# A change to a kernel

A Trainium2 kernel in raw Bass. Each change is traced through the code before it is run; then its result is given, and at the end why.

## The inputs

From the reference program:

~~~python
kernel_name = 'mk_xattn_seq_d2_seqx_r4_f3f353'
~~~

The reference program's inputs, by name, type and shape:

~~~text
x: float32 [8, 100, 512]
ctx_2048: float32 [8, 361, 512]
L0_xattn_w_q: float32 [512, 512]
L0_xattn_w_k: float32 [512, 512]
L0_xattn_w_v: float32 [512, 512]
L0_xattn_w_o: float32 [512, 512]
L0_xattn_alpha: float32 []
L1_xattn_ln1_scale: float32 [512]
L1_xattn_ln1_offset: float32 [512]
L1_xattn_wq1: float32 [512, 2048]
L1_xattn_bq1: float32 [2048]
L1_xattn_wk1: float32 [512, 2048]
L1_xattn_bk1: float32 [2048]
L1_xattn_wv1: float32 [512, 2048]
L1_xattn_bv1: float32 [2048]
L1_xattn_wo1: float32 [2048, 512]
L1_xattn_bo1: float32 [512]
L1_xattn_bias_k1: float32 [1, 1, 16, 128]
L1_xattn_bias_v1: float32 [1, 1, 16, 128]
L1_xattn_ln2_scale: float32 [512]
L1_xattn_ln2_offset: float32 [512]
L1_xattn_wq2: float32 [512, 2048]
L1_xattn_bq2: float32 [2048]
L1_xattn_wk2: float32 [512, 2048]
L1_xattn_bk2: float32 [2048]
L1_xattn_wv2: float32 [512, 2048]
L1_xattn_bv2: float32 [2048]
L1_xattn_wo2: float32 [2048, 512]
L1_xattn_bo2: float32 [512]
L1_xattn_bias_k2: float32 [1, 1, 16, 128]
L1_xattn_bias_v2: float32 [1, 1, 16, 128]
L1_xattn_ln_mlp_scale: float32 [512]
L1_xattn_ln_mlp_offset: float32 [512]
L1_xattn_w_fc1: float32 [512, 2048]
L1_xattn_b_fc1: float32 [2048]
L1_xattn_w_fc2: float32 [2048, 512]
L1_xattn_b_fc2: float32 [512]
~~~

## The kernel

This version passes the check below. Parts that the changes do not touch are left out, as marked.

~~~python
from contextlib import ExitStack
import numpy as np
import concourse.bass as bass
from concourse import mybir
F32 = mybir.dt.float32
F32R = mybir.dt.float32r
ACT = mybir.ActivationFunctionType
ALU = mybir.AluOpType
AX_X = mybir.AxisListType.X
P = 128
B, L, D = 8, 100, 512
S = 361
T = S + 1
H = 16
DC = D // P
HALVES = 2
TURNS = HALVES
NB = B // HALVES
# ... lines 19 to 22 left out
LAYERS = 2
FB = 16
# ... lines 25 to 32 left out
BLOCKS = [(j * BLK, min(BLK, H * L - j * BLK)) for j in range(-(-H * L // BLK))]
UNITS = [(0, 1), (2, 3), (4, 5), (6, 7), (8, 9), (10, 11, 12)]
WIDE = 350
PT_STEP = BLK + 1
STEPS = [(k, b) for k in range(len(UNITS)) for b in range(NB)]
LATE = (2, 4)
ASIDE = (7, 12, 15)
PIECES = {
    "start": "q0 q1 k0 q2 k1 k2",
    (0, 0, "a"): "q3", (0, 1, "a"): "k3", (0, 1, "b"): "q4", (0, 2, "a"): "k4",
    (1, 1, "a"): "v0", (1, 1, "b"): "v1", (1, 2, "a"): "q5 o0", (1, 2, "b"): "q6 k5", (1, 3, "a"): "o1 k6",
    (2, 0, "b"): "q7 v2 v3 o2 k7 v4", (2, 1, "a"): "o3", (2, 1, "m"): "q8", (2, 1, "b"): "o4",
    (2, 2, "a"): "k8", (2, 2, "b"): "q9", (2, 3, "a"): "k9",
    (3, 1, "a"): "v5", (3, 1, "b"): "v6", (3, 2, "a"): "q10 o5", (3, 2, "b"): "q11 k10", (3, 3, "a"): "o6 k11",
    (4, 0, "b"): "q12 v7 v8 o7 k12 v9", (4, 1, "a"): "o8", (4, 1, "m"): "q13", (4, 1, "b"): "o9",
    (4, 2, "a"): "k13", (4, 2, "b"): "q14", (4, 3, "a"): "k14",
    (5, 0, "b"): "q15 v10 o10 k15",
    "end": "v11 v12 v13 o11 v14 o12 v15 o13 o14 o15",
}
PLACES = ["start"] + [(k, b, place) for k, b in STEPS for place in "amb"] + ["end"]
KINDS = "qkvo"
def pieces(place):
    return [(word[0], int(word[1:])) for word in PIECES.get(place, "").split()]
ORDER = [piece for place in PLACES for piece in pieces(place)]
W_AT = {piece: i for i, piece in enumerate(ORDER)}
OUTPUTS = {"q": 1, "k": DC, "v": 1, "o": DC}
R_AT = {piece: sum(OUTPUTS[kind] for kind, _ in ORDER[:i]) for i, piece in enumerate(ORDER)}
R_LAYER = sum(OUTPUTS[kind] for kind, _ in ORDER)
W_LAYER = len(ORDER)
# ... lines 62 to 67 stand in the diff
T_AT = {at: i for i, at in enumerate(TURNED)}
S_AT = {at: i for i, at in enumerate(SCORED)}
S_LAYER = len(S_AT)
PARTS = [2 if len(unit) == 2 else DC for unit in UNITS]
U_AT = {(k, b): sum(PARTS[kk] for kk, _ in STEPS[:i]) for i, (k, b) in enumerate(STEPS)}
U_LAYER = sum(PARTS[k] for k, _ in STEPS)
UNIT_OF = [next(k for k, unit in enumerate(UNITS) if sum(BLOCKS[unit[-1]]) >= (h + 1) * L) for h in range(H)]
def build(nc, xT_d, ctxT_d, ctx_d, l0w_d, alpha_d, head_w_d, cols_d, rows_d, norm_d, mlp_w_d, mlp_b_d, out_d):
    s0_d = nc.dram_tensor("s0_scratch", (H * N,), F32).ap()
    diff_d = nc.dram_tensor("diff_scratch", (LAYERS * H, P), F32).ap()
    dv_d = nc.dram_tensor("dv_scratch", (2, LAYERS * H * P), F32).ap()
    with ExitStack() as ctx:
        def sb(name, shape, dt=F32, stack=ctx):
            return stack.enter_context(nc.sbuf_tensor(name, shape, dt))
        def split(name, shape, stack=ctx):
            return sb(name + "_hi", shape, F32R, stack), sb(name + "_lo", shape, F32R, stack)
        def sem(name):
            return ctx.enter_context(nc.semaphore(name))
        ident = sb("ident", [P, P])
        mean_w = sb("mean_w", [P, P])
        zero_col = sb("zero_col", [P, 1])
        eps_col = sb("eps_col", [P, 1])
        alpha_col = sb("alpha_col", [P, 1])
        flag = sb("flag", [P, 1])
        unused = sb("unused", [P, 1])
        stats = sb("stats", [P, 2, 4])
        norm_p = sb("norm_p", [P, DC, 3])
        cols = sb("cols", [P, 4, LAYERS * H])
        mlp_b = sb("mlp_b", [P, FB])
        k_dot = sb("k_dot", [P, LAYERS * H])
        s0_bias = sb("s0_bias", [H, LAYERS])
        w0_hi, w0_lo = split("w0", [P, DC, LAYERS * H])
# ... lines 100 to 103 left out
        r_hi = sb("ctx_rows_hi", [P, NB * 3, D], F32R)
# ... lines 105 to 108 left out
        r_lo = sb("ctx_rows_lo", [P, NB * 3, D], F32R)
# ... lines 110 to 113 left out
        with ExitStack() as single:
# ... lines 115 to 117 left out
            with ExitStack() as batches:
# ... lines 119 to 123 left out
                w0 = sb("w0", [P, DC, LAYERS * H], F32, batches)
# ... lines 125 to 127 left out
            rows_both = sb("rows_both", [LAYERS * H, 2, 2, P], F32, single)
            diff = sb("diff", [LAYERS * H, 2, P], F32, single)
            dv_hi, dv_lo = split("dv", [LAYERS * H, P], single)
# ... lines 131 to 142 left out
        with ExitStack() as layer_start:
            s0_rows = sb("s0_rows", [H, N], F32, layer_start)
# ... lines 145 to 159 left out
        alpha_ld, cols_ld, mlp_b_ld = sems("alpha_ld cols_ld mlp_b_ld")
# ... lines 161 to 170 left out
        rows_ld, diff_s, diff_out, kw_s, kw_sum, w0_hi_s, w0_s, kdot_s, kdot_done, b0_mm, b0_s = sems(
            "rows_ld diff_s diff_out kw_s kw_sum w0_hi_s w0_s kdot_s kdot_done b0_mm b0_s")
# ... lines 173 to 209 left out
            f0, f1 = BLOCKS[UNITS[k][0]][0], sum(BLOCKS[UNITS[k][-1]])
            turn = min(f1, (f0 // RING + 1) * RING)
            return [(0, turn - f0, ring(f0, turn - f0))] + [(turn - f0, f1 - f0, ring(turn, f1 - turn))] * (f1 > turn)
        def pt_columns(k, x):
            f0, rows = BLOCKS[UNITS[k][x]]
            start = f0 - BLOCKS[UNITS[k][0]][0]
            return slice(start, start + rows)
        def x_is(half, blocks):
            return half * (LAYERS + 1) + (blocks + 1)
        def later_out(j, turn, m):
            n = (0, DC, 2 * DC)[j + turn] + m
            return n, bank[1 + n % 3][:, 0:N]
        def norm_at(half, l):
            return half * 6 + l * 2
        block = ctx.enter_context(nc.Block())
        @block.sync
        def _(sp):
            def load_ctx_columns(use, b):
                sp.dma_start(c_in[:, :, b * T:(b + 1) * T], ctxT_d[use % TURNS * NB + b]).then_inc(ct_ld[b], 16)
            def load_ctx_rows(use, b):
                rows = ctx_d[use % TURNS * NB + b].rearrange("(t p) d -> p t d", p=CH)
                sp.dma_start(r_in[0:CH, 3 * b:3 * b + 3, :], rows).then_inc(cr_ld[b], 16)
            def load_stage(use, src):
                sp.dma_start(stage[use % STAGES][:, :], src).then_inc(stage_ld[use % STAGES], 16)
            def load_key_weights(i):
                wait(sp, kw_s, i - KEYS + 1)
# ... lines 236 to 260 stand in the diff
                sp.wait_ge(ls_mm, b + 1)
                load_ctx_columns(1, b)
# ... lines 263 to 273 stand in the diff
                wait(sp, stage_free, ph * W_LAYER + i - STAGES + 1)
                load_stage(ph * W_LAYER + i, head_w_d[((ph % LAYERS) * H + h) * 4 + KINDS.index(kind)])
            def load_bias_rows(ph, pair):
                if pair >= 2:
                    sp.wait_ge(y_mm, ph * R_LAYER + R_AT["v", 2 * pair - 3] + 1)
                elif ph > 0:
                    sp.wait_ge(y_mm, ph * R_LAYER)
                else:
                    sp.wait_ge(rows_clear, 2)
                    sp.wait_ge(dv_out, 32)
                at = ((ph % LAYERS) * H + 2 * pair) * P
                for row, part in ((0, 0), (32, 0), (64, 1)):
                    sp.dma_start(dv3[row:row + 1, pair % 2, :].bitcast(F32), dv_d[part:part + 1, at:at + 2 * P])\
                      .then_inc(dv_ld[pair % 2], 16)
            def load_norm(half, l):
                sp.wait_ge(x_ready, x_is(half, l))
                sp.dma_start(norm_p[:, :, :], norm_d[l]).then_inc(norm_ld, 16)
            for half in range(HALVES):
                for l in range(LAYERS):
                    ph = half * LAYERS + l
                    early = WBUFS + STAGES
                    if l == 0:
                        for i in range(early):
                            load_weights(ph, i)
                    load_norm(half, l)
                    sp.wait_ge(s0_row, ph + 1)
                    wait(sp, s_col, ph * S_LAYER)
                    sp.dma_start(s0_d.rearrange("(h n) -> h n", n=N), s0_rows[:, :]).then_inc(s0_out, 16)
                    sp.wait_ge(s0_out, ph * 16 + 16)
                    whole = len(BLOCKS) - 1
                    rows0 = s0_d[0:whole * BLK * NB].rearrange("(j p b) -> p j b", p=BLK, b=NB)
                    rows1 = s0_d[whole * BLK * NB:H * N].rearrange("(p b) -> p b", b=NB)
                    sp.dma_start(s0_cols[0:112, 0:whole, :], rows0[0:112]).then_inc(s0_ld, 16)
                    sp.dma_start(s0_cols[112:BLK, 0:whole, :], rows0[112:BLK]).then_inc(s0_ld, 16)
                    sp.dma_start(s0_cols[0:BLOCKS[whole][1], whole, :], rows1).then_inc(s0_ld, 16)
                    for i in range(early, W_LAYER):
                        load_weights(ph, i)
                        if ORDER[i][0] == "v" and ORDER[i][1] % 2 == 0:
                            load_bias_rows(ph, ORDER[i][1] // 2)
                    if l + 1 < LAYERS:
                        for i in range(early):
                            load_weights(ph + 1, i)
                sp.wait_ge(x_ready, x_is(half, LAYERS))
                sp.dma_start(norm_p[:, :, :], norm_d[LAYERS]).then_inc(norm_ld, 16)
                for fb in range(FB):
# ... lines 319 to 328 stand in the diff
                    sp.dma_start(out_d[half, :, m, :], y_out[:, m, :]).then_inc(landed, 16)
            sp.wait_ge(landed, (HALVES * DC + 1) * 16)
        @block.gpsimd
        def _(pool):
            def copy(out, in_):
                return nc.gpsimd.tensor_tensor(out, in_, zero_col[0:in_.shape[0], :].broadcast_to(tuple(in_.shape)), ALU.add)
            nc.gpsimd.memset(zero_col[:, :], 0.0).then_inc(const0, 1)
            nc.gpsimd.memset(ident[:, :], 0.0).then_inc(const0, 1)
            pool.wait_ge(const0, 2)
            nc.gpsimd.affine_select(out=ident[:, :], in_=ident[:, :], compare_op=ALU.not_equal, fill=1.0, base=0,
                                    pattern=[[-1, P]], channel_multiplier=1).then_inc(const_ready, 1)
            def ctx_rows_lo(use, b):
                at = slice(3 * b, 3 * b + 3)
                pool.wait_ge(cr_hi_s, use * NB + b + 1)
                nc.gpsimd.tensor_tensor(r_lo[0:CH, at, :], r_in[0:CH, at, :], r_hi[0:CH, at, :].bitcast(F32),
                                        ALU.subtract).then_inc(cr_lo_s, 1)
            def key_diff():
                pool.wait_ge(rows_ld, 16)
                nc.gpsimd.tensor_tensor(diff[:, :, :], rows_both[:, :, 1, :], rows_both[:, :, 0, :], ALU.subtract)\
                  .then_inc(diff_s, 1)
                pool.wait_ge(diff_s, 1)
                copy(dv_hi[:, :], diff[:, 1, :]).then_inc(dv_hi_s, 1)
                pool.wait_ge(dv_hi_s, 1)
                nc.gpsimd.tensor_tensor(dv_lo[:, :], diff[:, 1, :], dv_hi[:, :].bitcast(F32), ALU.subtract)\
                  .then_inc(dv_lo_s, 1)
                pool.wait_ge(cols_ld, 16)
                nc.gpsimd.tensor_tensor(k_dot[:, :], cols[:, BIAS_K, :], cols[:, BK, :], ALU.subtract).then_inc(kdot_s, 1)
                pool.wait_ge(kdot_s, 1)
                nc.gpsimd.tensor_tensor(k_dot[:, :], k_dot[:, :], cols[:, BQ, :], ALU.mult).then_inc(kdot_done, 1)
            def key_weights(i):
                pool.wait_ge(kb_ld[i % KEYS], i // KEYS * 32 + 32)
                wait(pool, kw_sum, i - 1)
                nc.gpsimd.tensor_tensor(kw[:, i % 2, :, :], key_stage[:, i % KEYS, :].rearrange("p (c k) -> p c k", k=P),
                                        kb[:, i % KEYS, :].unsqueeze(1).broadcast_to((P, DC, P)), ALU.mult).then_inc(kw_s, 1)
            def split_weights(ph, i):
                use = ph * W_LAYER + i
                held = stage[use % STAGES][:, :]
                hi, lo = w_hi[i % WBUFS][:, :], w_lo[i % WBUFS][:, :]
                pool.wait_ge(stage_ld[use % STAGES], use // STAGES * 16 + 16)
                if i >= WBUFS:
                    user = ORDER[i - WBUFS]
                    pool.wait_ge(y_mm, ph * R_LAYER + R_AT[user] + OUTPUTS[user[0]])
                elif ph > 0:
                    pool.wait_ge(y_mm, ph * R_LAYER)
                copy(hi, held).then_inc(w_hi_s, 1)
                pool.wait_ge(w_hi_s, ph * W_LAYER + i + 1)
                nc.gpsimd.tensor_tensor(lo, held, hi.bitcast(F32), ALU.subtract).then_inc(stage_free, 1)
            keys = iter(range(LAYERS * H))
# ... lines 377 to 393 stand in the diff
                    ph = half * LAYERS + l
                    for i in range(W_LAYER):
                        if ph == 0 and i == WBUFS - 1:
                            pool.wait_ge(w0_s, LAYERS)
                            pool.wait_ge(dv_out, 32)
                            pool.wait_ge(lr_mm, 3 * DC)
                            nc.gpsimd.memset(dv3[:, :, :].bitcast(F32), 0.0).then_inc(rows_clear, 1)
                            nc.gpsimd.memset(pb3[:, :, :].bitcast(F32), 0.0).then_inc(rows_clear, 1)
                        split_weights(ph, i)
                pool.wait_ge(x_ready, x_is(half, LAYERS))
                def w1_low(k):
                    pool.wait_ge(w1_hi_s, half * FB + k + 1)
                    nc.gpsimd.tensor_tensor(w1_lo[:, k % 2, :], mlp_stage[k % 4][:, 0, :],
                                            w1_hi[:, k % 2, :].bitcast(F32), ALU.subtract).then_inc(w1_ready, 1)
                def w2_low(k):
                    pool.wait_ge(w2_hi_s, half * FB + k + 1)
                    nc.gpsimd.tensor_tensor(w2_lo[:, k % 2, :], mlp_stage[k % 4][:, 1, :],
                                            w2_hi[:, k % 2, :].bitcast(F32), ALU.subtract).then_inc(w2_ready, 1)
                again = half + 1 < HALVES
                w1_low(0)
                w2_low(0)
                w1_low(1)
                for fb in range(FB):
                    if fb + 2 < FB:
# ... lines 418 to 425 stand in the diff
                pe.matmul(out, a_h, x_hi, start=start, stop=False)
                pe.matmul(out, a_h, x_lo, start=False, stop=False)
                return pe.matmul(out, a_l, x_hi, start=False, stop=stop)
            def product(out, a_h, a_l, x_hi, x_lo):
                for c in range(DC):
                    mm = mm3(out, a_h(c), a_l(c), x_hi(c), x_lo(c), start=(c == 0), stop=(c == DC - 1))
                return mm
            def key_bias():
                pe.wait_ge(kdot_done, 1)
                pe.wait_ge(lu_copied, TURNS * NB)
                for l in range(LAYERS):
                    mm = pe.matmul(bank[7][0:H, l:l + 1], k_dot[:, l * H:(l + 1) * H], mean_w[:, 0:1])
                mm.then_inc(b0_mm, 1)
            def single_head():
                for j in range(2):
                    for c in range(DC):
                        pe.wait_ge(l0w_ld[j * DC + c], 32)
                        for g in range(DC):
                            mm = pe.matmul(bank[j * DC + g], chunk(l0w[2 * j][:, c, :], g), l0w[2 * j + 1][:, c, :],
                                           start=(c == 0), stop=(c == DC - 1))
                            if c == DC - 1:
                                mm.then_inc(lw_mm, 1)
                def queries0():
                    pe.wait_ge(x_lo_s, 1)
                    pe.wait_ge(lw_lo, DC)
# ... lines 451 to 502 left out
                for g in range(TURNS * NB):
# ... lines 504 to 526 left out
            def norm_sums(k2):
# ... lines 528 to 532 left out
                for n in range(2):
                    pe.wait_ge(n_sq, k2 + n + 1)
# ... lines 535 to 538 left out
            def layer(half, l):
                ph = half * LAYERS + l
                pe.wait_ge(x_ready, x_is(half, l))
                norm_sums(norm_at(half, l))
                if ph == 0:
                    pe.wait_ge(w0_s, LAYERS)
                pe.wait_ge(n_lo, norm_at(half, l) + 2)
                first = slice(l * H, (l + 1) * H)
                product(bank[PT_BANK][0:H, 0:N], lambda c: w0_hi[:, c, first], lambda c: w0_lo[:, c, first],
# ... lines 548 to 566 left out
                def values(h):
                    k = UNIT_OF[h]
                    last = ph * U_LAYER + U_AT[k, NB - 1]
                    pe.wait_ge(pb_hi, ph * len(STEPS) + STEPS.index((k, NB - 1)) + 1)
                    pe.wait_ge(pb_lo, ph * len(STEPS) + STEPS.index((k, NB - 1)) + 1)
# ... lines 572 to 578 left out
                    pe.wait_ge(dv_ld[h // 2 % 2], (ph * (H // 4) + h // 4 + 1) * 48)
# ... lines 580 to 628 left out
                pe.wait_ge(ct_lo_s, (TURNS + half) * NB)
                pe.wait_ge(cr_lo_s, (TURNS + half) * NB)
# ... lines 631 to 666 left out
            def mlp_block(half):
                pe.wait_ge(x_ready, x_is(half, LAYERS))
                norm_sums(norm_at(half, LAYERS))
                pe.wait_ge(n_lo, norm_at(half, LAYERS) + 2)
# ... lines 671 to 688 left out
            single_head()
            for half in range(HALVES):
# ... lines 691 to 694 left out
        def _(act):
            def copy(out, in_):
                return nc.scalar.activation(out, in_, ACT.Copy)
            def ctx_columns_hi(use, b):
                ctx_b = slice(b * T, (b + 1) * T)
                act.wait_ge(ct_ld[b], use * 16 + 16)
                copy(c_hi[:, :, ctx_b], c_in[:, :, ctx_b]).then_inc(ct_hi_s, 1)
            def ctx_rows_hi(use, b):
                at = slice(3 * b, 3 * b + 3)
                act.wait_ge(cr_ld[b], use * 16 + 16)
                copy(r_hi[0:CH, at, :], r_in[0:CH, at, :]).then_inc(cr_hi_s, 1)
            def single_head():
# ... lines 707 to 741 left out
                ctx_columns_hi(0, 0)
                ctx_rows_hi(0, 0)
                ctx_columns_hi(0, 1)
                weights_hi(0)
                ctx_rows_hi(0, 1)
                ctx_columns_hi(0, 2)
                weights_hi(1)
                queries0_hi(0)
                ctx_rows_hi(0, 2)
                queries0_hi(1)
                ctx_columns_hi(0, 3)
                queries0_hi(2)
                queries0_hi(3)
                ctx_rows_hi(0, 3)
                exp0(0)
                exp0(1)
                for g in range(TURNS * NB):
# ... lines 759 to 770 left out
                    if g == 2:
                        ctx_columns_hi(1, 0)
                        ctx_rows_hi(1, 0)
                    if g == 3:
                        queries1_hi(2)
                        turned_hi(g)
                        ctx_columns_hi(1, 1)
                        queries1_hi(3)
                        ctx_rows_hi(1, 1)
                        exp0(4)
                        ctx_columns_hi(1, 2)
                        ctx_rows_hi(1, 2)
                        exp0(5)
                    if g == 4:
                        ctx_columns_hi(1, 3)
                        ctx_rows_hi(1, 3)
# ... lines 787 to 789 left out
            def norm_act(k2, after_roots, next_function):
                load_table(ACT.Sqrt)
                for n in range(2):
                    act.wait_ge(n_cen, k2 + n + 1)
                    nc.scalar.activation(sq[:, n, :, :], cen[:, n, :, :], ACT.Square).then_inc(n_sq, 1)
                for n in range(2):
                    act.wait_ge(n_var, k2 + n + 1)
# ... lines 797 to 800 left out
                for n in range(2):
                    act.wait_ge(n_scaled, k2 + n + 1)
# ... lines 803 to 806 left out
            def layer(half, l):
                ph = half * LAYERS + l
                if ph == 0:
                    act.wait_ge(b0_mm, 1)
                    nc.scalar.activation(s0_bias[:, :], bank[7][0:H, 0:LAYERS], ACT.Copy, scale=HEAD_SCALE * D)\
                        .then_inc(b0_s, 1)
                norm_act(norm_at(half, l), lambda: None, ACT.Exp)
                act.wait_ge(n_lo, norm_at(half, l) + 2)
# ... lines 815 to 817 left out
                nc.scalar.activation(s0_rows[:, :].rearrange("h (q b) -> h b q", b=NB),
                                     bank[PT_BANK][0:H, 0:N].rearrange("h (b q) -> h b q", q=L), ACT.Identity,
# ... lines 820 to 824 left out
                def bias_of(kind, h):
                    return cols[:, kind, l * H + h:l * H + h + 1]
# ... lines 827 to 851 left out
                def probs_hi(k, b, x):
# ... lines 853 to 856 left out
                    wait(act, pb_hi, ph * len(STEPS) + STEPS.index((k, b)))
# ... lines 858 to 916 left out
            def mlp_block(half):
                def w1_high(k):
                    act.wait_ge(mstage_ld[k % 4], half * (FB // 4 * 16) + k // 4 * 16 + 16)
                    if k >= 2:
                        act.wait_ge(g_mm, half * FB + k - 1)
                    copy(w1_hi[:, k % 2, :], mlp_stage[k % 4][:, 0, :]).then_inc(w1_hi_s, 1)
                def w2_high(k):
                    act.wait_ge(mstage_ld[k % 4], half * (FB // 4 * 16) + k // 4 * 16 + 16)
                    if k >= 2:
                        act.wait_ge(m_mm, (half * FB + k - 1) * DC)
                    copy(w2_hi[:, k % 2, :], mlp_stage[k % 4][:, 1, :]).then_inc(w2_hi_s, 1)
                again = half + 1 < HALVES
                norm_act(norm_at(half, LAYERS), lambda: w1_high(0), ACT.Gelu)
                w2_high(0)
                w1_high(1)
                act.wait_ge(n_lo, norm_at(half, LAYERS) + 2)
                for fb in range(FB):
                    act.wait_ge(g_mm, half * FB + fb + 1)
                    if fb >= 2:
                        act.wait_ge(g_lo_s, half * FB + fb - 1)
                    nc.scalar.activation(gelu[:, fb % 2, :], bank[fb % 2][:, 0:N], ACT.Gelu, bias=mlp_b[:, fb:fb + 1])\
                      .then_inc(g_gelu, 1)
                    act.wait_ge(g_gelu, half * FB + fb + 1)
                    if fb >= 2:
                        act.wait_ge(m_mm, (half * FB + fb - 1) * DC)
                    copy(g_hi[:, fb % 2, :], gelu[:, fb % 2, :]).then_inc(g_hi_s, 1)
                    if fb + 2 < FB:
# ... lines 944 to 952 stand in the diff
                for l in range(LAYERS):
                    layer(half, l)
                mlp_block(half)
        @block.vector
        def _(dve):
            sub = ALU.subtract
            def low(out, value, hi):
                return nc.vector.tensor_tensor(out, value, hi.bitcast(F32), sub)
            def low_biased(out, value, bias, hi):
                return nc.vector.scalar_tensor_tensor(out=out, in0=value, scalar=bias, in1=hi.bitcast(F32), op0=ALU.add,
                                                      op1=sub)
            def low_scaled(out, value, scale, hi):
                return nc.vector.scalar_tensor_tensor(out=out, in0=value, scalar=scale, in1=hi.bitcast(F32), op0=ALU.mult,
                                                      op1=sub)
            def block_done():
                nc.vector.memset(flag[:, :], 0.0).then_inc(x_ready, 1)
            def ctx_columns_lo(use, b):
                dve.wait_ge(ct_hi_s, use * NB + b + 1)
                ctx_b = slice(b * T, (b + 1) * T)
                low(c_lo[:, :, ctx_b], c_in[:, :, ctx_b], c_hi[:, :, ctx_b]).then_inc(ct_lo_s, 1)
            def key_sums(i):
                dve.wait_ge(kw_s, i + 1)
                nc.vector.tensor_reduce(w0[:, :, i], kw[:, i % 2, :, :], AX_X, ALU.add).then_inc(kw_sum, 1)
            def key_parts():
                dve.wait_ge(kw_sum, LAYERS * H)
                nc.vector.tensor_copy(w0_hi[:, :, :], w0[:, :, :]).then_inc(w0_hi_s, 1)
                dve.wait_ge(w0_hi_s, 1)
                low(w0_lo[:, :, :], w0[:, :, :], w0_hi[:, :, :]).then_inc(w0_s, LAYERS)
            def single_head():
# ... lines 982 to 1002 left out
                    nc.vector.reciprocal(st[:, 3:4], st[:, 2:3]).then_inc(ls_rcp, 1)
                    dve.wait_ge(ls_rcp, g + 1)
                    nc.vector.tensor_scalar(p, p, st[:, 3:4], None, ALU.mult).then_inc(ls_norm, 1)
                def probs0_lo(g):
                    dve.wait_ge(lp_hi, g + 1)
                    low(p0_lo[0:CH, g % 2, :, :].rearrange("p t q -> p (t q)"), bank[6][0:CH, 0:3 * L],
                        p0_hi[0:CH, g % 2, :, :].rearrange("p t q -> p (t q)")).then_inc(lp_lo, 1)
                def turned_lo(g):
                    u_hi, u_lo = attended(g // NB)
                    dve.wait_ge(lu_hi, g + 1)
                    low(u_lo[:, :, batch(g % NB)], bank[0][:, 0:DC * L].rearrange("p (m q) -> p m q", q=L),
                        u_hi[:, :, batch(g % NB)]).then_inc(lu_lo, 1)
                def residual(turn, m):
                    n, out = later_out(1, turn, m)
                    dve.wait_ge(lr_mm, n + 1)
                    nc.vector.scalar_tensor_tensor(out=xT[:, m, :], in0=out, scalar=alpha_col[:, 0:1],
                                                   in1=(xT, x1)[turn][:, m, :], op0=ALU.mult, op1=ALU.add)\
                        .then_inc(lr_done, 1)
                keys = iter(range(LAYERS * H))
                def some_key_sums(count):
                    for _ in range(count):
                        key_sums(next(keys))
                dve.wait_ge(x_hi_s, 1)
                low(h_lo[:, :, :], xT[:, :, :], h_hi[:, :, :]).then_inc(x_lo_s, 1)
                ctx_columns_lo(0, 0)
                ctx_columns_lo(0, 1)
# ... lines 1029 to 1035 stand in the diff
                queries0_lo(2)
# ... lines 1037 to 1044 stand in the diff
                for g in range(TURNS * NB):
                    turn, b = divmod(g, NB)
                    if b < 2:
                        normalise0(g + 1)
                    probs0_lo(g)
                    if g == 0:
                        dve.wait_ge(x_hi_s, 2)
                        low(x1_lo[:, :, :], x1[:, :, :], x1_hi[:, :, :]).then_inc(x_lo_s, 1)
                    if b < 2:
                        maxima0(g + 2)
                        if b == 1:
                            normalise0(g + 2)
                    elif turn == 0:
                        queries1_lo(b - 2)
                    else:
# ... lines 1060 to 1067 stand in the diff
                        queries1_lo(2)
# ... lines 1069 to 1099 stand in the diff
                    for c in range(DC):
                        f = nc.vector.tensor_scalar(cen[:, n, c, :], cen[:, n, c, :],
                                                    norm_p[:, c, SCALE_COL:SCALE_COL + 1], None, ALU.mult)
                    f.then_inc(n_by_scale, 1)
                for n in range(2):
                    dve.wait_ge(n_sd, k2 + n + 1)
                    nc.vector.reciprocal(rstd[:, n, :], rstd[:, n, :]).then_inc(n_rstd, 1)
                    dve.wait_ge(n_by_scale, k2 + n + 1)
                    dve.wait_ge(n_rstd, k2 + n + 1)
                    r = rstd[:, n, :].unsqueeze(1).broadcast_to((P, DC, NQ))
                    nc.vector.tensor_tensor(cen[:, n, :, :], cen[:, n, :, :], r, ALU.mult).then_inc(n_scaled, 1)
                for n in range(2):
                    dve.wait_ge(n_hi, k2 + n + 1)
                    for c in range(DC):
                        f = low_biased(h_lo[:, c, piece(n)], cen[:, n, c, :], norm_p[:, c, OFFSET_COL:OFFSET_COL + 1],
                                       h_hi[:, c, piece(n)])
                    f.then_inc(n_lo, 1)
                for c in range(DC):
                    r = nc.vector.tensor_scalar(xT[:, c, :], xT[:, c, :], norm_p[:, c, RES_COL:RES_COL + 1], None,
                                                ALU.add)
# ... lines 1120 to 1126 stand in the diff
                    return columns(bank[R_BANK + n % RBUFS][:, 0:N])
                def hi_made(kind, h, m=0):
                    at = W_AT[kind, h]
                    dve.wait_ge(y_hi, ph * (R_LAYER - H * DC) + sum(OUTPUTS[x] for x, _ in ORDER[:at] if x != "o") + m + 1)
                def bias_of(kind, h):
                    return cols[:, kind, l * H + h:l * H + h + 1]
                def queries_lo(h):
                    hi_made("q", h)
                    q_hi, q_lo = made_queries(h)
                    low_biased(q_lo, made("q", h), bias_of(BQ, h), q_hi).then_inc(y_done, 1)
                def through_keys_lo(h):
                    for m in range(DC):
                        hi_made("k", h, m)
                        low_scaled(a_lo[:, m, :, slot(h)], made("k", h, m), HEAD_SCALE, a_hi[:, m, :, slot(h)])\
                            .then_inc(y_done, 1)
                def values_lo(h):
                    hi_made("v", h)
                    low_biased(a_lo[:, 0, :, slot(h)], made("v", h), bias_of(BV, h), a_hi[:, 0, :, slot(h)])\
                        .then_inc(y_done, 1)
                def add_output(h):
                    for m in range(DC):
                        n = ph * R_LAYER + R_AT["o", h] + m
                        dve.wait_ge(y_mm, n + 1)
                        nc.vector.tensor_tensor(columns(xT[:, m, :]), made("o", h, m), columns(xT[:, m, :]), ALU.add)\
                            .then_inc(y_done, 1)
                def run_pieces(place):
# ... lines 1153 to 1172 left out
                def probs_lo(k, b, x):
# ... lines 1174 to 1177 left out
                    wait(dve, pb_lo, ph * len(STEPS) + STEPS.index((k, b)))
# ... lines 1179 to 1235 left out
                        run_pieces((k, b, "b"))
                        if len(UNITS[k]) == 3:
                            maxima(k, b, 2)
                            probs_lo(k, b, 1)
                            normalise(k, b, 2)
                    before = k, b
                probs_lo(*before, len(UNITS[before[0]]) - 1)
                first_rows_lo(*before)
                attended_lo(*before)
                run_pieces("end")
                dve.wait_ge(y_done, (ph + 1) * R_LAYER)
                block_done()
            def mlp_block(half):
                again = half + 1 < HALVES
                norm_dve(norm_at(half, LAYERS), half * 3 + 2)
                def gate_lo(fb):
                    dve.wait_ge(g_hi_s, half * FB + fb + 1)
                    low(g_lo[:, fb % 2, :], gelu[:, fb % 2, :], g_hi[:, fb % 2, :]).then_inc(g_lo_s, 1)
                gate_lo(0)
                for fb in range(FB):
                    last = fb == FB - 1
                    if not last:
                        gate_lo(fb + 1)
                    if again and last:
                        dve.wait_ge(xn_ld, 16)
                    for m in range(DC):
# ... lines 1262 to 1275 stand in the diff
                for l in range(LAYERS):
                    layer(half, l)
                mlp_block(half)
def kernel(**inputs):
    import concourse.bacc as _bacc
    from concourse import mybir as _mybir
    from concourse.bass_utils import run_bass_kernel_spmd as _run
    a = {k: np.asarray(v) for k, v in inputs.items()}
    def rows(m):
        return np.moveaxis(m.reshape(m.shape[:-2] + (m.shape[-2] // P, P, m.shape[-1])), -3, -2)
    def head_cols(m):
        return rows(np.moveaxis(m.reshape(D, H, P), 1, 0)).reshape(H, P, D)
    def both(name):
        return np.stack([a[f"L1_xattn_{name}1"], a[f"L1_xattn_{name}2"]])
    def layer_w(i):
        w = {n: a[f"L1_xattn_{n}{i}"] for n in ("wq", "wk", "wv", "wo")}
        return np.stack([head_cols(w["wq"]), w["wk"].T.reshape(H, P, D), head_cols(w["wv"]), w["wo"].reshape(H, P, D)], 1)
    def norm_cols(*names):
        return np.stack([a[f"L1_xattn_{n}"].reshape(DC, P).T for n in names], 2)
    x = a["x"].reshape(HALVES, N, D)[::-1]
    context = np.concatenate([a["ctx_2048"][NB:], a["ctx_2048"][:NB]])
    zero = np.zeros_like(context[:, :1])
    context = np.concatenate([zero, context, zero], 1)
    arrays = {
        "xT": rows(x.transpose(0, 2, 1)),
# ... lines 1301 to 1305 left out
        "head_w": np.concatenate([layer_w(1), layer_w(2)]).reshape(LAYERS * H * 4, P, D),
        "cols": np.stack([both(n).reshape(LAYERS * H, P).T for n in ("bq", "bk", "bv", "bias_k")], 1),
        "rows": np.stack([both(n).reshape(LAYERS * H, P) for n in ("bk", "bias_k", "bv", "bias_v")], 1)
        .reshape(LAYERS * H, 2, 2, P),
# ... lines 1310 to 1312 left out
        "mlp_b": a["L1_xattn_b_fc1"].reshape(FB, P).T,
# ... lines 1314 to 1319 left out
    out = nc.dram_tensor("out_dram", (HALVES, P, DC, N), F32, kind="ExternalOutput").ap()
# ... lines 1321 to 1323 left out
~~~

## The check

Each version is built for the chip and then run in the instruction-level simulator with its race detector on. The run must end, and the outputs must be finite and agree with the reference within bounds. A version can fail by a data race, a semaphore race, a deadlock, NaN or inf, wrong values, a read of memory that it has not written, or a refusal by the build. The simulator fills memory that was never written with NaN and refuses most reads of bytes that still belong to an earlier tile.

## Change 1, to the kernel above

~~~diff
--- before.py
+++ after.py
@@ -62,6 +62,8 @@
 RBUFS = 3
 WBUFS = 4
 KEYS = 4
+CTX_COLUMNS_AT = (5, 7, 9, 11)
+CTX_ROWS_AT = (6, 8, 10, 12)
 STAGES = 2
 TURNED = [(k, b, x) for k, b in STEPS for x in range(len(UNITS[k]))]
 SCORED = sorted(TURNED, key=lambda at: (at[0], *((at[2], at[1]) if at[0] in LATE and at[1] < 2 else (2, at[1])), at[2]))
@@ -236,25 +238,25 @@
                 sp.dma_start(kb[:, i % KEYS, :], diff_d[i].partition_broadcast(P)).then_inc(kb_ld[i % KEYS], 16)
                 sp.dma_start(key_stage[:, i % KEYS, :], head_w_d[i * 4 + KINDS.index("q")]).then_inc(kb_ld[i % KEYS], 16)
             sp.dma_start(xT[:, :, :], xT_d[0]).then_inc(x_ld[0], 16)
-            sp.dma_start(cols[:, :, :], cols_d).then_inc(cols_ld, 16)
-            sp.dma_start(rows_both[:, :, :, :], rows_d).then_inc(rows_ld, 16)
             load_ctx_columns(0, 0)
             load_ctx_rows(0, 0)
+            sp.dma_start(rows_both[:, :, :, :], rows_d).then_inc(rows_ld, 16)
+            sp.dma_start(cols[:, :, :], cols_d).then_inc(cols_ld, 16)
+            for b in range(1, NB):
+                load_ctx_columns(0, b)
+                load_ctx_rows(0, b)
             sp.wait_ge(diff_s, 1)
             sp.dma_start(diff_d, diff[:, 0, :]).then_inc(diff_out, 16)
             sp.wait_ge(dv_lo_s, 1)
             sp.dma_start(dv_d[0].rearrange("(h k) -> h k", k=P), dv_hi[:, :].bitcast(F32)).then_inc(dv_out, 16)
             sp.dma_start(dv_d[1].rearrange("(h k) -> h k", k=P), dv_lo[:, :].bitcast(F32)).then_inc(dv_out, 16)
-            for b in range(1, NB):
-                load_ctx_columns(0, b)
-                load_ctx_rows(0, b)
-            sp.dma_start(alpha_col[:, :], alpha_d.partition_broadcast(P)).then_inc(alpha_ld, 16)
-            sp.dma_start(mlp_b[:, :], mlp_b_d).then_inc(mlp_b_ld, 16)
             sp.wait_ge(diff_out, 16)
             for i in range(4):
                 load_key_weights(i)
             sp.wait_ge(lw_mm, 8)
             sp.dma_start(x1[:, :, :], xT_d[1]).then_inc(x_ld[1], 16)
+            sp.dma_start(alpha_col[:, :], alpha_d.partition_broadcast(P)).then_inc(alpha_ld, 16)
+            sp.dma_start(mlp_b[:, :], mlp_b_d).then_inc(mlp_b_ld, 16)
             for i in range(4, 8):
                 load_key_weights(i)
             for b in range(NB):
@@ -263,11 +265,11 @@
                 sp.wait_ge(lu_mm, b + 1)
                 load_ctx_rows(1, b)
                 load_key_weights(8 + b)
-            for i in range(12, 18):
+            for i in range(12, 22):
                 load_key_weights(i)
             sp.wait_ge(lr_done, 2 * DC)
             sp.dma_start(out_d[1], xT[:, :, :]).then_inc(landed, 16)
-            for i in range(18, LAYERS * H):
+            for i in range(22, LAYERS * H):
                 load_key_weights(i)
             def load_weights(ph, i):
                 kind, h = ORDER[i]
@@ -319,10 +321,9 @@
                     if fb >= 4:
                         sp.wait_ge(w2_ready, half * FB + fb - 3)
                     sp.dma_start(mlp_stage[fb % 4][:, :, :], mlp_w_d[fb]).then_inc(mstage_ld[fb % 4], 16)
-                    if half + 1 < HALVES and fb == 3:
-                        for b in range(NB):
-                            load_ctx_columns(TURNS, b)
-                            load_ctx_rows(TURNS, b)
+                    if half + 1 < HALVES and 4 <= fb < 4 + 2 * NB:
+                        (load_ctx_columns, load_ctx_rows)[fb % 2](TURNS, (fb - 4) // 2)
+                    if half + 1 < HALVES and fb == 4 + 2 * NB:
                         sp.dma_start(x_next[:, :, :], out_d[1]).then_inc(xn_ld, 16)
                 for m in range(DC):
                     sp.wait_ge(m_add, half * FB * DC + (DC * (FB - 1) + m + 1))
@@ -377,17 +378,20 @@
             def some_key_weights(count):
                 for _ in range(count):
                     key_weights(next(keys))
+            key_diff()
             ctx_rows_lo(0, 0)
-            key_diff()
             ctx_rows_lo(0, 1)
-            some_key_weights(6)
             ctx_rows_lo(0, 2)
             some_key_weights(2)
             ctx_rows_lo(0, 3)
-            some_key_weights(2)
-            for b in range(NB):
-                ctx_rows_lo(1, b)
-                some_key_weights(2)
+            some_key_weights(6)
+            ctx_rows_lo(1, 0)
+            some_key_weights(4)
+            ctx_rows_lo(1, 1)
+            some_key_weights(3)
+            ctx_rows_lo(1, 2)
+            some_key_weights(3)
+            ctx_rows_lo(1, 3)
             some_key_weights(LAYERS * H - 18)
             for half in range(HALVES):
                 for l in range(LAYERS):
@@ -418,8 +422,8 @@
                         w1_low(fb + 2)
                     if fb + 1 < FB:
                         w2_low(fb + 1)
-                    if again and fb % 4 == 3:
-                        ctx_rows_lo(TURNS, fb // 4)
+                    if again and fb in CTX_ROWS_AT:
+                        ctx_rows_lo(TURNS, CTX_ROWS_AT.index(fb))
         @block.tensor
         def _(pe):
             def mm3(out, a_h, a_l, x_hi, x_lo, start=True, stop=True):
@@ -944,9 +948,10 @@
                         w1_high(fb + 2)
                     if fb + 1 < FB:
                         w2_high(fb + 1)
-                    if again and fb % 4 == 2:
-                        ctx_columns_hi(TURNS, fb // 4)
-                        ctx_rows_hi(TURNS, fb // 4)
+                    if again and fb in CTX_COLUMNS_AT:
+                        ctx_columns_hi(TURNS, CTX_COLUMNS_AT.index(fb))
+                    if again and fb in CTX_ROWS_AT:
+                        ctx_rows_hi(TURNS, CTX_ROWS_AT.index(fb))
             single_head()
             act.wait_ge(const_ready, 3)
             for half in range(HALVES):
@@ -1029,7 +1034,6 @@
                 weights_lo(0)
                 ctx_columns_lo(0, 2)
                 weights_lo(1)
-                some_key_sums(4)
                 queries0_lo(0)
                 queries0_lo(1)
                 ctx_columns_lo(0, 3)
@@ -1037,8 +1041,6 @@
                 queries0_lo(3)
                 dve.wait_ge(lw_mm, 8)
                 nc.vector.memset(prob0[:, :, 0:1], 0.0)
-                some_key_sums(2)
-                dve.wait_ge(alpha_ld, 16)
                 maxima0(0)
                 normalise0(0)
                 maxima0(1)
@@ -1060,8 +1062,8 @@
                         residual(0, b)
                     if b > 0:
                         turned_lo(g - 1)
-                    if 0 < g < 3:
-                        some_key_sums(1)
+                    if g < 3:
+                        some_key_sums((2, 3, 3)[g])
                     if g == 2:
                         ctx_columns_lo(1, 0)
                     if g == 3:
@@ -1069,31 +1071,33 @@
                         turned_lo(g)
                         ctx_columns_lo(1, 1)
                         queries1_lo(3)
+                        dve.wait_ge(alpha_ld, 16)
+                        some_key_sums(2)
                         residual(0, 0)
                         maxima0(4)
                         normalise0(4)
                         residual(0, 1)
                         ctx_columns_lo(1, 2)
                         maxima0(5)
+                        some_key_sums(2)
                     if g == 4:
-                        some_key_sums(2)
                         ctx_columns_lo(1, 3)
-                    if 4 < g < 7:
+                    if 3 < g < 7:
                         some_key_sums(3)
                 turned_lo(7)
                 dve.wait_ge(landed, 16)
                 for m in range(DC):
                     some_key_sums(2)
                     residual(1, m)
-                some_key_sums(LAYERS * H - 24)
-                key_parts()
                 dve.wait_ge(lr_done, 3 * DC)
                 block_done()
-            def norm_dve(k2, norms):
+                return lambda: (some_key_sums(LAYERS * H - 29), key_parts())
+            def norm_dve(k2, norms, beside_squares=lambda: None):
                 for n in range(2):
                     dve.wait_ge(n_mean, k2 + n + 1)
                     mean = bank[5 + n][:, 0:NQ].unsqueeze(1).broadcast_to((P, DC, NQ))
                     nc.vector.tensor_tensor(cen[:, n, :, :], xT[:, :, piece(n)], mean, sub).then_inc(n_cen, 1)
+                beside_squares()
                 dve.wait_ge(norm_ld, norms * 16 + 16)
                 for n in range(2):
                     dve.wait_ge(n_sq, k2 + n + 1)
@@ -1120,7 +1124,7 @@
                 r.then_inc(n_res, 1)
             def layer(half, l):
                 ph = half * LAYERS + l
-                norm_dve(norm_at(half, l), half * 3 + l)
+                norm_dve(norm_at(half, l), half * 3 + l, last_keys if ph == 0 else lambda: None)
                 dve.wait_ge(landed, half * (DC * 16) + 16)
                 def made(kind, h, m=0):
                     n = R_AT[kind, h] + m
@@ -1262,14 +1266,14 @@
                         dve.wait_ge(m_mm, (half * FB + fb) * DC + m + 1)
                         nc.vector.tensor_tensor((y_out if last else xT)[:, m, :], bank[2 + m][:, 0:N],
                                                 xT[:, m, :], ALU.add).then_inc(m_add, 1)
-                    if again and fb % 4 == 2:
-                        ctx_columns_lo(TURNS, fb // 4)
+                    if again and fb in CTX_COLUMNS_AT:
+                        ctx_columns_lo(TURNS, CTX_COLUMNS_AT.index(fb))
                 if again:
                     dve.wait_ge(m_add, (half + 1) * FB * DC)
                     nc.vector.tensor_copy(xT[:, :, :], x_next[:, :, :]).then_inc(x_ready, 1)
             nc.vector.memset(mean_w[:, :], 1.0 / D).then_inc(const_ready, 1)
             nc.vector.memset(eps_col[:, :], EPS).then_inc(const_ready, 1)
-            single_head()
+            last_keys = single_head()
             dve.wait_ge(cols_ld, 16)
             dve.wait_ge(mlp_b_ld, 16)
             for half in range(HALVES):
~~~

### Trace

1. Hunks in order.
 - Constants: `CTX_COLUMNS_AT = (5,7,9,11)`, `CTX_ROWS_AT = (6,8,10,12)`.
 - SP start: `rows_both` and `cols` loads follow ctx (0,0); ctx (0,1..3) precede `wait_ge(diff_s, 1)`; `alpha_col` and `mlp_b` follow the x1 load.
 - SP: 22 key loads instead of 18 come before `wait_ge(lr_done, 2 * DC)`.
 - SP MLP: the context reload spreads over fb 4 to 11, and x_next is loaded at fb 12.
 - Pool: `key_diff` first, key weights regrouped; in the MLP, `ctx_rows_lo` moves.
 - ACT MLP: the context copies move.
 - DVE: key sums regrouped, the `alpha_ld` wait moved, the last sums and `key_parts` returned as a lambda run in `norm_dve` after `n_cen`; `ctx_columns_lo` moves in the MLP.

2. Totals. There are LAYERS*H = 32 keys. Pool: 2+6+4+3+3 = 18, then 32-18 = 14, making 32. DVE: 2+3+3 = 8, g=3 gives 2+2 (12), g=4,5,6 give 9 (21), the m loop gives 8 (29), the lambda gives 32-29 = 3. SP: 4+4+4+10+10 = 32. All agree, so `next(keys)` never runs out and `key_parts` waits for `kw_sum` 32, which is reached.

3. Startup. Can Pool's early `key_diff` stall SP? It waits for `rows_ld` 16 and `cols_ld` 16; SP issues both before it waits for `diff_s`. ctx (0,b) loads have no preceding wait. SP then needs `dv_lo_s`, which `key_diff` gives without any context. No cycle. Key loads 0..3 follow `diff_out` 16, so `diff_d` has landed before it is broadcast.

4. First key sums. `key_weights(i)` needs `kw_sum` >= i-1, load i needs `kw_s` >= i-3, and `key_sums(i)` needs `kw_s` >= i+1. Weights 0 and 1 come after `ctx_rows_lo(0,2)`, whose `ctx_rows_hi(0,2)` stands before ACT's exp0. At g=0 DVE sums 0,1. Weights 2..7 follow `ctx_rows_lo(0,3)`, and `ctx_rows_hi(0,3)` also stands before exp0(0). At g=1 sums 2,3,4 need `kw_s` 5: load 4 needs `kw_s` 1 and `lw_mm` 8. At g=2 sums 5,6,7 need load 7, hence `kw_s` 4, hence `kw_sum` 2 from g=0. Met.

5. Middle. After weight 7 Pool takes `ctx_rows_lo(1,0)`: it needs `cr_hi_s` 5, from ACT at g=2, with the load after `lu_mm` 1. At g=3 DVE sums 8,9 before `maxima0(4)`. Weight 9 needs load 9, which SP issues after `ls_mm` 2 and `lu_mm` 2, both behind DVE's `turned_lo(3)`. ACT's exp0(4) is not needed. Sums 10,11 need load 11 after `ls_mm` 4, `lu_mm` 4 and `kw_s` 8; weight 11 needs `kw_sum` 10, given by sums 8,9. Met.

6. g=4: sums 12..14 need Pool past `ctx_rows_lo(1,1)`, `cr_hi_s` 6, which ACT makes before exp0(4). g=5: sums 15..17 need `cr_hi_s` 7, from ACT in its g=3 body. g=6: sums 18..20 need `cr_hi_s` 8, from ACT in g=4. ACT's `ctx_columns_hi(1,3)` precedes that and DVE's `ctx_columns_lo(1,3)` precedes the g=4 sums, so no cycle appears.

7. SP at `lr_done`. Does DVE need a key load that sits behind it? Before `dve.wait_ge(landed, 16)` DVE has summed 0..20. SP issues loads to 21 first; load 21 needs `kw_s` 18, i.e. weight 17 with `kw_sum` 16, reached in g=5. With the old limit of 18, sums 18..20 would have needed later loads; 22 covers them. The m loop's sums 21..28 use loads 22..28, issued after `out_d[1]`. Met.

8. Alpha. The wait is now before `residual(0, 0)` in g=3; the residual in the `else` branch is at g>=6. The alpha load follows `lw_mm` 8 and needs nothing of DVE's later work. `mlp_b_ld` is still waited on after `single_head`. Closed.

9. Lambda. Pool's `key_weights(31)` needs `kw_sum` 30, so it waits until the lambda. Before it DVE needs `n_mean` from PE, and PE's `norm_sums` comes before its `w0_s` wait. ACT squares after `n_cen`. PE waits `w0_s` 2 before reading `w0_hi`, `w0_lo`; the final `w0_s` increment is LAYERS = 2. Pool waits for `w0_s` before clearing dv3 and pb3. `last_keys` is assigned before the layer loop and called only for ph 0. No deadlock, and no early read of w0.

10. Does cen, sq or norm_p share bytes with w0, kw or key_stage? w0 lives in the nested stack `batches`, and the old code finished it before `x_ready`. The allocations of cen and kw are left out. The printed s0_rows write follows the PE product, which follows `w0_s`, so that one is safe. The rest cannot be settled from printed lines.

11. Removed order before `memset(prob0)`: the old four key sums implied `kw_s` 4 and thus a finished `key_diff`; the new code has only `lw_mm` 8. rows_both and diff are allocated after `batches` closes, so they may share bytes with tensors of that stack. Placement is left out.

12. MLP reload. SP at fb=4+2b loads columns b, at 5+2b rows b: `(columns, rows)[fb % 2]`, index (fb-4)//2 = 0,0,1,1,2,2,3,3. ACT takes columns at 5+2b and rows at 6+2b, after `w1_high(fb + 2)`, whose stage load lies later on SP than the context issue; the waits are for use 2, 48. Issue is not landing, but those waits need the full count. DVE at 5+2b waits for `ct_hi_s` 9+b; it has already passed `gate_lo(fb+1)`. Pool at 6+2b waits for `cr_hi_s` 9+b; ACT there needs g_mm 7+2b and `m_mm` of block 5+2b, whose weights Pool has already split. Last trips are 11 and 12, below 16.

13. Overwrites: c_in and r_in last had readers in single_head, and SP is past `x_ready` for the MLP. The PE's readers of c_hi and r_hi finished with layer 1. x_next loads at fb 12, while DVE waits `xn_ld` at fb 15; SP there needs only `w2_ready` 9. Closed.

14. Weighing: every count and wait cycle closes. The riskiest new access is the late read of kw and write of w0 beside the norm. Its consumers are held by `pe.wait_ge(w0_s, LAYERS)` and Pool's same wait; only unseen placement could turn it, or the earlier prob0 clear, into a race. The forecast is a pass, with a data race as the main alternative.

Verdict before the run: it passes the check (chance of passing: 69 in 100).

### Result

The version passed the check.

## Why change 1 passed

A near version deadlocked:

~~~text
DeadlockException: Deadlock detected!
simulate(): machine quiescent with 12 timeline(s) still parked — deadlock:
  Core 0: PL waits for SP, SP waits for DVE, DVE waits for PL.
  Core 0: PL is stuck at I-1031 (EventSemaphore, just before kernel.py:362): kb_ld2 (Sem168) is 128 and must be >= 160. SP I-142 (DMACopy, kernel.py:238) would add 16, but comes 1 instruction after I-140, where SP is stuck; 7 more instructions would add to it.
  Core 0: SP is stuck at I-140 (DMACopy, kernel.py:271): lr_done (Sem140) is 7 and must be >= 8. DVE I-20220 (TensorScalarPtr, kernel.py:1023) would add 1, but comes 4 instructions after I-20212, where DVE is stuck; 4 more instructions would add to it.
[cut]
~~~

From that version to this one:

~~~diff
--- before.py
+++ after.py
@@ -266,9 +266,9 @@
                 load_ctx_rows(1, b)
                 load_key_weights(8 + b)
-            for i in range(12, 18):
+            for i in range(12, 22):
                 load_key_weights(i)
             sp.wait_ge(lr_done, 2 * DC)
             sp.dma_start(out_d[1], xT[:, :, :]).then_inc(landed, 16)
-            for i in range(18, LAYERS * H):
+            for i in range(22, LAYERS * H):
                 load_key_weights(i)
             def load_weights(ph, i):
~~~

The place most likely to break is the ring of SP, DVE and Pool around `sp.wait_ge(lr_done, 2 * DC)`. The eighth `lr_done` comes from `residual(0, 3)`, which DVE runs at g = 7. Before it, DVE runs `some_key_sums((2, 3, 3)[g])` for g = 0..2 (8 sums), 2 + 2 at g = 3 (12), and three each at g = 4, 5 and 6 (21). So it must finish sums 0..20 first, and each needs its key load from SP.

The line that keeps this right is `for i in range(12, 22):`. It puts loads up to 21 ahead of the wait. Load 21 needs `kw_s` 18, that is weight 17, which needs `kw_sum` 16; DVE gives that at g = 5. Nothing there needs the eighth `lr_done`.

The near version had `range(12, 18)`. Its message fits exactly. Pool waits for `kb_ld2` to go from 128 to 160, and `i // KEYS * 32 + 32` with `i % KEYS` = 2 gives i = 18. The DMA that would add to it stands behind SP's wait, where `lr_done` is 7 of 8. DVE is stuck 4 instructions before the residual: sums 18, 19 and 20 and `probs0_lo(7)`. The rule, that a queue held at a wait issues nothing behind it, comes from the message and the code.

On a chip. No chip run of this version is shown, and a pass in the simulator leaves that open.

The trace in hindsight. The forecast was right. Step 7 decided it: it compared DVE's sums 0..20 with SP's loads up to 21 and said the old limit of 18 would fail, which the near run confirms. One detail of it is false: "The m loop's sums 21..28 use loads 22..28". Sum 21 uses load 21, issued before the wait; only 22..28 come after `out_d[1]`. The conclusion stands. Steps 10 and 11 rested on left-out allocations. The pass, with the race detector on, shows no race in the simulator from late `w0` and `kw` accesses or from the earlier `prob0` clear; it does not show where those tensors lie. Step 13 assumed `x_next` placement unprinted.

To carry over. When work is regrouped between engines that feed each other through a small ring of buffers, count how many items the consumer needs before it gives the increment the loader waits for, and check that all those loads stand ahead of that wait.
